# A change to a kernel

A Trainium2 kernel in raw Bass. Each change is traced through the code before it is run; then its result is given, and at the end why.

## The inputs

The reference program's inputs, by name, type and shape:

~~~text
L0_attn_hidden_states: float32 [8, 512, 128]
L0_attn_Wq: float32 [128, 128]
L0_attn_Wk: float32 [128, 128]
L0_attn_Wv: float32 [128, 128]
L0_attn_Wlr: float32 [32, 128]
L0_attn_Wg: float32 [128, 128]
L0_attn_Wo: float32 [128, 128]
L0_attn_cq: float32 [128, 4]
L0_attn_ck: float32 [128, 4]
L0_attn_cv: float32 [128, 4]
L0_attn_W_in_init: float32 [1, 4, 16, 8]
L0_attn_W_out_init: float32 [1, 4, 16, 8]
L0_attn_ln_g: float32 [8]
L0_attn_ln_b: float32 [8]
L0_ffn_W_router: float32 [8, 128]
L0_ffn_W_gate: float32 [8, 512, 128]
L0_ffn_W_up: float32 [8, 512, 128]
L0_ffn_W_down: float32 [8, 128, 512]
L1_attn_in_proj_w: float32 [128, 512]
L1_attn_conv_w: float32 [256, 1, 4]
L1_attn_conv_b: float32 [256]
L1_attn_x_proj_w: float32 [256, 96]
L1_attn_dt_proj_w: float32 [64, 256]
L1_attn_dt_proj_b: float32 [256]
L1_attn_A_log: float32 [256, 16]
L1_attn_D_param: float32 [256]
L1_attn_out_proj_w: float32 [256, 128]
L1_ffn_gate_w: float32 [128, 8]
L1_ffn_gate_b: float32 [8]
L1_ffn_w1: float32 [8, 128, 512]
L1_ffn_b1: float32 [8, 512]
L1_ffn_w2: float32 [8, 512, 128]
L1_ffn_b2: float32 [8, 128]
~~~

## The kernel

This version passes the check below. Parts that the changes do not touch are left out, as marked.

~~~python
from contextlib import ExitStack
import concourse.bass as bass
from concourse import mybir
F32 = mybir.dt.float32
BF16 = mybir.dt.bfloat16
I32 = mybir.dt.int32
U32 = mybir.dt.uint32
ALU = mybir.AluOpType
ACT = mybir.ActivationFunctionType
AX_X = mybir.AxisListType.X
P = 128
B, L, D = 8, 512, 128
T = B * L
NT = T // P
G4 = NT // 4
H, HD, DI, CH = 16, 8, 4, 16
NCH = L // CH
E = 8
F = 512
FC = F // P
CONV = 4
# ... lines 22 to 24 left out
DIN, NS, DTR = 256, 16, 64
GD = DIN // P
# ... lines 27 to 37 left out
def flat(a):
    return a if len(a.shape) == 2 else a.rearrange("p a b -> p (a b)") if len(a.shape) == 3 else a.rearrange("p a b c -> p (a b c)")
class Region:
    def __init__(self, tile):
        self.cols, self.at = flat(tile), 0
    def take(self, *shape):
        n = 1
        for s in shape:
            n *= s
        a = self.cols[:, self.at:self.at + n]
        self.at += n
        assert self.at <= self.cols.shape[1]
        if len(shape) == 2:
            a = a.rearrange("p (a b) -> p a b", a=shape[0])
        if len(shape) == 3:
            a = a.rearrange("p (a b c) -> p a b c", a=shape[0], b=shape[1])
        return a
class Order:
    def __init__(self, eng, sem):
        self.eng, self.sem, self.base, self.n = eng, sem, 0, 0
    def mark(self, ins):
        self.n += 1
        ins.then_inc(self.sem, 1)
        return self.n
    def wait(self, n=None):
        n = self.n if n is None else n
        v = self.base + n
        self.eng.wait_ge(self.sem, v)
# ... lines 66 to 68 left out
    def loop(self, c, first, per):
        self.base, self.n = c * per + first, 0
    def end(self, first, per, trips):
        assert self.n == per, (self.n, per)
        self.base, self.n = first + per * trips, 0
    def total(self):
        return self.base + self.n
def build(nc, d):
    with ExitStack() as ctx:
        def sb(name, shape, dt=F32):
            return ctx.enter_context(nc.sbuf_tensor(name, shape, dt))
        def sem(name):
            return ctx.enter_context(nc.semaphore(name))
        def dram(name, shape):
            return nc.dram_tensor(name, shape, F32).ap()
        qkv_scr = dram("qkv_scr", [3, P, T])
        lr_scr = dram("lr_scr", [2 * H, T])
        o_scr = dram("o_scr", [P, T])
        slots_x = dram("slots_x", [TILES_A * P, D])
# ... lines 88 to 93 stand in the diff
        ones = sb("ones", [P, P])
        iota_e = sb("iota_e", [P, E])
        iota_t = sb("iota_t", [P, TILES_A])
        first_of_e = sb("first_of_e", [P, E, NT])
        x = sb("x", [P, NT, D])
        xn = sb("xn", [P, NT, D])
# ... lines 100 to 103 left out
        wproj = sb("wproj", [P, 4 * P])
# ... lines 105 to 112 left out
        cv = sb("cv", [P, 4, L])
        gateT = sb("gateT", [P, T])
        K = sb("K", [P, HD, L])
        V = sb("V", [P, HD, L])
        Q = sb("Q", [P, HD, L])
        O = sb("O", [P, HD, L])
        nrm = sb("nrm", [P, 2, L])
        LR = sb("LR", [P, 2, L])
# ... lines 121 to 142 left out
        xg, xgT, yg = r.take(TPS, D), r.take(TPS, P), r.take(TPS, D)
        r = Region(xn[:])
        th, hid, hidT = r.take(TPS, F), r.take(TPS, F), r.take(2, F)
        r = Region(cv[:])
        GA, GB, GC, GV = (r.take(DI, HD, CH) for _ in range(4))
        r = Region(x[:])
        LZ = r.take(2, L)
        PK, PV = (r.take(DI, CH, HD) for _ in range(2))
        PQ = r.take(HD, DI, CH)
        SC, CS = r.take(DI * HD, CH + 1), r.take(DI * HD, CH + 1)
        EK, EQ = r.take(DI, CH), r.take(DI, CH)
        r = Region(LZ)
        OP = r.take(DI, HD, CH)
        SI, SA, SV, SD, EA, EB, EC, ED = (r.take(DI, CH) for _ in range(8))
# ... lines 157 to 162 left out
        GR = sb("GR", [P, 4, DI * HD])
        seg = sb("seg", [P, DI * HD, CH + 1])
        r = Region(wg_a[:])
        w_bc1 = r.take(GD, 3 * 2 * NS)
        w_inp, w_x1, w_dt1, w_o1 = r.take(2 * DIN), r.take(GD, DTR), r.take(DIN), r.take(GD, D)
        conv_w1, conv_b1, dt_b1, d_1 = r.take(GD, CONV), r.take(GD), r.take(GD), r.take(GD)
        a_neg, w_rt1, b_rt1, b_e1, b_e2 = r.take(GD, NS), r.take(E), r.take(E), r.take(E, FC), r.take(E * D)
        w_e2_odd, xg1_odd = r.take(FC, D), r.take(CT, D)
        r = Region(wu_a[:])
        w_e1_even, w_e1_odd, w_e2_even, hid1 = r.take(F), r.take(F), r.take(FC, D), r.take(FC, CAP)
        r = Region(wd_a[:])
        xg1_even, xgT1, yg1, dA_far = r.take(CT, D), r.take(CAP), r.take(CT, D), r.take(4, L)
        w_e1, w_e2, xg1 = (w_e1_even, w_e1_odd), (w_e2_even, w_e2_odd), (xg1_even, xg1_odd)
        pick_wide = gateT[0:3 * 2 * NS, :].rearrange("p (r c) -> p r c", c=P)
        pick = flat(cv[:]).bitcast(BF16).rearrange("p (r c) -> p r c", c=P)[0:3 * 2 * NS]
        even_odd = [Region(K[:]), Region(gateT[:])]
        h1, res1, del1, dh1 = ([r.take(GD, L) for r in even_odd] for _ in range(4))
# ... lines 180 to 191 stand in the diff
        s1 = O[:].rearrange("p e t -> p (e t)")
        x_loaded = sem("x_loaded")
        w_loaded = sem("w_loaded")
# ... lines 195 to 198 left out
        dve_order = sem("dve_order")
# ... lines 200 to 271 left out
        inp_ps = sem("inp_ps")
        tap1_first = sem("tap1_first")
        conv1_done = sem("conv1_done")
        h1_ready = sem("h1_ready")
        xd_ps = sem("xd_ps")
        xd_copied = sem("xd_copied")
        dl_ps = sem("dl_ps")
# ... lines 279 to 290 stand in the diff
        e1_loaded = [sem(f"e1_loaded{k}") for k in range(2)]
        moe_ps = sem("moe_ps")
        moe_out = sem("moe_out")
# ... lines 294 to 302 left out
        bc_rest1 = sem("bc_rest1")
        bc_mid = sem("bc_mid")
# ... lines 305 to 314 stand in the diff
        ZEROED = 16 * (TILES_A // 4 + E * CAP // (4 * P))
        def since(eng, s, v):
            if not (isinstance(v, int) and v <= 0):
                eng.wait_ge(s, v)
        def all_rows(eng, row, start=None, end=None):
            row(0, 0, 1, [], False)
            row(1, 1, 2, [(0, 0, 0), (1, 0, 1)], True)
            if start:
                start()
            with eng.Fori(0, (B - 4) // 2) as i:
                if start:
                    start(i)
                row(i * 2 + 2, 0, i * 2 + 3, [(i * 2 + 2, i + 1, 0)], True)
                row(i * 2 + 3, 1, i * 2 + 4, [(i * 2 + 3, i + 1, 1)], True)
            if end:
# ... lines 330 to 341 stand in the diff
                      1: {2: 1, 5: 1, 7: 1, 10: 2, 11: 3, 12: 2, 13: 1, 14: 1, 15: 1},
                      2: {2: 3, 5: 3, 7: 3, 10: 2, 11: 2, 12: 4, 13: 4, 14: 3, 15: 2}}[len(experts)]
            at = sum(v for k, v in counts.items() if k < n)
            return seq[at:at + counts.get(n, 0)], sum(u[4] for u in seq[:at])
        block = ctx.enter_context(nc.Block())
        @block.sync
        def _(sp):
# ... lines 349 to 351 left out
            for dst, src in ((wproj[:], "wproj"), (wlr[:], "wlr"), (wo[:], "wo"),
# ... lines 353 to 357 left out
            def heads_load(b):
                for w, dst in ((1, K), (2, V), (0, Q)):
                    cu = 3 * b + w
                    sp.wait_ge(stored[cu % 4], 16 * (cu // 4 + 1))
                    sp.dma_start(dst[b * H:(b + 1) * H, :, :],
                                 qkv_scr[w].rearrange("(h e) (b t) -> b h e t", h=H, b=B)[b]).then_inc(heads_loaded, 16)
                sp.wait_ge(lr_stored[b % 2], 16 * (b // 2 + 1))
                sp.dma_start(LZ[b * H:(b + 1) * H, :, :],
                             lr_scr.rearrange("(h j) (b t) -> b h j t", h=H, b=B)[b]).then_inc(heads_loaded, 16)
            sp.wait_ge(xn_ready, NT)
            for cu in range(NCU):
                b, w = divmod(cu, 3)
                sp.wait_ge(silu_done, cu + 1)
                sp.dma_start(qkv_scr[w, :, b * L:(b + 1) * L], cv[:, cu % 4, :]).then_inc(stored[cu % 4], 16)
                if w == 0 and b >= 1:
                    sp.wait_ge(lr_copied, b)
                    sp.dma_start(lr_scr[:, (b - 1) * L:b * L], LR[0:2 * H, (b - 1) % 2, :]).then_inc(lr_stored[(b - 1) % 2], 16)
                if w == 2 and b >= 1:
                    heads_load(b - 1)
            sp.wait_ge(lr_copied, B)
            sp.dma_start(lr_scr[:, (B - 1) * L:B * L], LR[0:2 * H, (B - 1) % 2, :]).then_inc(lr_stored[(B - 1) % 2], 16)
            heads_load(B - 1)
# ... lines 380 to 383 left out
            with sp.Fori(0, ROUTED_STEPS - 1) as c:
# ... lines 385 to 399 left out
            for b in range(B):
                sp.dma_start(o_scr.rearrange("(h e) (b t) -> b h e t", h=H, b=B)[b],
                             O[b * H:(b + 1) * H, :, :]).then_inc(o_stored, 16)
            sp.wait_ge(o_stored, 16 * B)
            sp.dma_start(K[:].rearrange("p a b -> p (a b)"), o_scr).then_inc(oT_loaded, 16)
            sp.wait_ge(y_copied, TILES_A + 1)
            for dst, src in ((w_inp, "w_in1"), (flat(w_x1), "w_x1"), (flat(w_bc1), "w_bc1"), (w_dt1[0:DTR, :], "w_dt1"), (flat(w_o1), "w_o1"),
                             (flat(conv_w1), "conv_w1"), (conv_b1, "conv_b1"), (dt_b1, "dt_b1"), (d_1, "d_1"),
                             (flat(a_neg), "a_log"), (w_rt1, "w_rt1"), (b_rt1, "b_rt1"), (flat(b_e1), "b_e1"),
                             (b_e2[0:1, :], "b_e2")):
                src = d[src].partition_broadcast(P).rearrange("p o e -> p (o e)") if src == "b_rt1" else d[src]
                sp.dma_start(dst, src).then_inc(w1_loaded, 16)
            def expert_loads(e, k):
                sp.dma_start(w_e1[k], d["w_e1"][bass.ds(e * P, P), :]).then_inc(e1_loaded[k], 16)
                sp.dma_start(flat(w_e2[k]), d["w_e2"][:, bass.ds(e * FC * D, FC * D)]).then_inc(e1_loaded[k], 16)
                sp.dma_start(xg1[k], slots_x1[bass.ds(e * CAP, CAP), :].rearrange("(i p) c -> p i c", p=P)).then_inc(e1_loaded[k], 16)
# ... lines 416 to 430 stand in the diff
            sp.wait_ge(out_stored, 16 * G4)
        @block.gpsimd
        def _(pool):
            o = Order(pool, pool_order)
            o.mark(pool.memset(ident[:], 0.0))
# ... lines 436 to 438 left out
            o.link(pool.memset(seg[:], 1.0))
            pool.affine_select(out=ident[:], in_=ident[:], compare_op=ALU.not_equal, fill=1.0, base=0,
                               pattern=[[-1, P]], channel_multiplier=1).then_inc(consts_ready, 1)
            pool.affine_select(out=upper[:], in_=ones[:], compare_op=ALU.is_ge, fill=0.0, base=0,
# ... lines 443 to 448 left out
            pool.memset(seg[:, :, 0], 0.0).then_inc(consts_ready, 1)
# ... lines 450 to 458 left out
            def scatter(lo, hi):
                for i in range(lo, hi):
                    for j in range(2):
                        pool.indirect_dma_start(out=slots_x, out_offset=bass.IndirectOffsetOnAxis(ap=sl_put[:, j, i:i + 1], axis=0),
                                                in_=xn[:, i, :], in_offset=None).then_inc(scattered, 16)
# ... lines 464 to 468 left out
            def gather(lo, hi):
                for i in range(lo, hi):
                    for j, dst in enumerate((xn[:], xnT[:].rearrange("p (i c) -> p i c", c=D))):
# ... lines 472 to 493 left out
            for i in range(NT):
                for j in range(2):
                    pool.indirect_dma_start(out=slots_x1, out_offset=bass.IndirectOffsetOnAxis(ap=sl_put[:, j, i:i + 1], axis=0),
                                            in_=xn[:, i, :], in_offset=None, bounds_check=E * CAP - 1,
                                            oob_is_err=False).then_inc(scattered1, 16)
            def delta_sum(r, s, g):
                pool.wait_ge(sp_log, r * GD + (g + 1))
                pool.tensor_tensor(del1[s][:, g, :], del1[s][:, g, :], sp1[:, g, :], ALU.add).then_inc(delta_ready, 1)
            def delta_h(r, s, g):
# ... lines 503 to 527 stand in the diff
                                            in_offset=bass.IndirectOffsetOnAxis(ap=sl_get[:, j, i:i + 1], axis=0)
                                            ).then_inc(y1_gathered, 16)
        @block.tensor
        def _(pe):
            pe.wait_ge(consts_ready, 6)
            def transposes(layer):
                for g in range(G4):
# ... lines 535 to 537 left out
                    for j in range(4):
                        i = 4 * g + j
                        pe.wait_ge(xn_ready, layer * NT + i + 1)
                        t = pe.transpose(ps[:, g % 2, j * P:(j + 1) * P], xn[:, i, :], ident[:])
                    t.then_inc(xnT_ps, 1)
            def router(layer, w):
# ... lines 544 to 549 left out
                pe.matmul(ps[:, 1, 0:NT * E], upper[:], mk, start=True, stop=True).then_inc(ranks_ps, 1)
# ... lines 551 to 553 left out
            for b in range(B):
                rhs = xnT[:, b * L:(b + 1) * L]
                pe.wait_ge(xnT_copied, b + 1)
                for w in range(3):
# ... lines 558 to 560 left out
                    pe.matmul(ps[:, 2 + cu % 4, :], wproj[:, w * P:(w + 1) * P], rhs, start=True, stop=True).then_inc(proj_ps, 1)
# ... lines 562 to 564 left out
                pe.matmul(ps[:, 6, :], wproj[:, 3 * P:4 * P], rhs, start=True, stop=True).then_inc(gate_ps, 1)
# ... lines 566 to 569 left out
            def up(c, k):
# ... lines 571 to 573 left out
                pe.transpose(ps[:, 0, 0:P], xg[:, k, :], ident[:]).then_inc(xg_used, 1)
# ... lines 575 to 647 left out
            def piece(c, half, k, p, part):
                if p == 0:
                    pe.wait_ge(e1_loaded[k], half * 48 + 48)
                if p != 10 or part == 0:
                    since(pe, moe_out, c * PIECES + (2 if p == 2 else 10 if p >= 10 else p - 1))
                bank = ps[:, 6 + p % 2, :]
                if p < 2:
                    for i in range(4 * p, min(4 * p + 4, CT)):
                        m = pe.transpose(bank[:, (i % 4) * P:(i % 4 + 1) * P], xg1[k][:, i, :], ident[:])
                elif p < 10:
# ... lines 658 to 668 left out
            def inner(r, g):
                pe.matmul(ps[:, (6, 7, 7, 6)[g], :], w_inp[:, g * P:(g + 1) * P], xnT[:, bass.ds(r * L, L)], start=True, stop=True).then_inc(inp_ps, 1)
            def low_rank(r, s):
                pe.wait_ge(h1_ready, r * GD + GD)
                for g in range(GD):
                    m = pe.matmul(ps[0:DTR, 6, :], w_x1[:, g, :], h1[s][:, g, :], start=(g == 0), stop=(g == GD - 1))
                m.then_inc(xd_ps, 1)
            def b_and_c(r, s):
                for g in range(GD):
                    m = pe.matmul(ps[0:3 * 2 * NS, 7, :], w_bc1[:, g, :], h1[s][:, g, :], start=(g == 0), stop=(g == GD - 1))
# ... lines 679 to 705 stand in the diff
                    for g in range(GD):
                        m = pe.matmul(ps[:, 4, j * D:(j + 1) * D], h1[s][:, g, j * P:(j + 1) * P], w_o1[:, g, :], start=(g == 0), stop=(g == GD - 1))
                m.then_inc(s1_ps, 1)
# ... lines 709 to 726 stand in the diff
                    if nxt is not None:
                        if n == 0:
                            pe.wait_ge(sp_ready, nxt * GD)
                            since(pe, moe_out, out)
# ... lines 731 to 734 left out
                        if n == 3:
                            pe.wait_ge(conv1_done, nxt * GD + 2)
                            since(pe, moe_out, out - 1)
                            inner(nxt, 2)
                            since(pe, moe_out, out)
# ... lines 740 to 744 left out
                        if n == 6:
                            pe.wait_ge(res_ready, nxt * GD + 1)
                            since(pe, moe_out, out)
                            b_and_c(nxt, t)
                        if n == 8:
                            pe.wait_ge(bc_rest1, nxt + 1)
                            pe.wait_ge(xd_copied, nxt + 1)
                            since(pe, moe_out, out - 1)
                            delta(nxt, 0)
                            since(pe, moe_out, out)
# ... lines 755 to 761 left out
                    if nxt is not None and n == 5:
                        pe.wait_ge(res_ready, nxt * GD + 2)
                        since(pe, moe_out, out + len(now) - 1)
# ... lines 765 to 771 left out
            low_rank(0, 0)
            b_and_c(0, 0)
            pe.wait_ge(xd_copied, 1)
# ... lines 775 to 783 stand in the diff
            o = Order(act, act_order)
            for s in (y_copied, o_copied, o_ps, op_ready):
                act.sem_inc(s, 1)
# ... lines 787 to 790 left out
            for g in range(G4):
                act.wait_ge(xnT_ps, g + 1)
                act.activation(xnT[:, g * 512:(g + 1) * 512], ps[:, g % 2, :], ACT.Copy).then_inc(xnT_copied, 1)
# ... lines 794 to 797 left out
            for cu in range(NCU):
# ... lines 799 to 802 left out
                act.activation(cv[:, cu % 4, :], ps[:, 2 + cu % 4, :], ACT.Copy, scale=taps[:, w, 3:4]).then_inc(tap_first, 1)
                if cu >= 1:
                    silu(cu - 1)
                if w == 2:
                    act.wait_ge(gate_ps, b + 1)
                    act.activation(gateT[:, b * L:(b + 1) * L], ps[:, 6, :], ACT.Copy).then_inc(gate_copied, 1)
# ... lines 809 to 811 left out
                    act.activation(LR[0:2 * H, b % 2, :], ps[0:2 * H, 7, :], ACT.Copy).then_inc(lr_copied, 1)
# ... lines 813 to 815 left out
            act.wait_ge(heads_loaded, 16 * 4 * B)
# ... lines 817 to 827 left out
            act.activation(LR[:], LR[:], ACT.Ln, bias=1.0).then_inc(lr_log, 1)
            act.preload_act_table(ACT.Tanh)
            temper = HD ** -0.5
            def xT(c, k):
                act.wait_ge(xg_used, c * TPS - (FIRST * TPS - k - 1))
                act.activation(xgT[:, k, :], ps[:, 0, 0:P], ACT.Copy).then_inc(xgT_copied, 1)
# ... lines 834 to 836 left out
            def hT(c, k):
# ... lines 838 to 840 left out
                act.activation(hidT[:, k % 2, :], ps[:, 5, :], ACT.Copy).then_inc(hidT_copied, 1)
            def y(c, k):
                act.wait_ge(y_ps, c * TPS - (FIRST * TPS - k - 1))
                act.wait_ge(y_stored[k], c * 16 - (FIRST - 1) * 16)
                act.activation(yg[:, k, :], ps[:, 6, 0:D], ACT.Copy, scale=0.5).then_inc(y_copied, 1)
            def o_copy(c):
                act.wait_ge(o_ps, c + 2)
                act.activation(O[:, :, bass.ds(c * CH, CH)], ps[:, 7, 0:HD * CH].rearrange("p (d l) -> p d l", d=HD), ACT.Copy).then_inc(o_copied, 1)
# ... lines 849 to 893 left out
            act.activation(V[:], O[:], ACT.Square).then_inc(o_squared, 1)
# ... lines 895 to 903 left out
            for g in range(G4):
                act.wait_ge(xnT_ps, G4 + g + 1)
                act.activation(xnT[:, g * 512:(g + 1) * 512], ps[:, g % 2, :], ACT.Copy).then_inc(xnT_copied, 1)
            o.link(act.activation(a_neg, a_neg, ACT.Exp))
            o.link(act.activation(a_neg, a_neg, ACT.Copy, scale=-1.0))
            act.wait_ge(logits_ready, 2)
            act.activation(lg, lg, ACT.Exp).then_inc(probs_ready, 1)
            def piece(c, p):
                if p == 0:
                    since(act, moe_out, c * PIECES)
                    o.mark(act.activation(b_e1_now[:], b_e1[:, bass.ds(c, 1), :].rearrange("p a b -> p (a b)"), ACT.Copy))
# ... lines 915 to 918 left out
                if p < 2:
                    w = min(4, CT - 4 * p) * P
                    i = act.activation(xgT1[:, 4 * p * P:4 * p * P + w], bank[:, 0:w], ACT.Copy)
                elif p < 10:
# ... lines 923 to 925 left out
                else:
# ... lines 927 to 929 left out
                    i = act.activation(yg1[:, 4 * (p - 10):4 * (p - 10) + w, :], bank[:, 0:w * D].rearrange("p (i c) -> p i c", c=D), ACT.Copy)
                i.then_inc(moe_out, 1)
            act.wait_ge(pick_order, 4)
            act.activation(pick, pick_wide, ACT.Copy).then_inc(pick_ready, 1)
            def taps1(r, s):
                for g in range(GD):
                    act.wait_ge(inp_ps, r * (2 * GD) + (g + 1))
                    act.activation(h1[s][:, g, :], ps[:, 6 + g, :], ACT.Identity, scale=conv_w1[:, g, 3:4], bias=conv_b1[:, g:g + 1]).then_inc(tap1_first, 1)
            def silus(r, s):
                for g in range(GD):
                    act.wait_ge(inp_ps, r * (2 * GD) + (GD + g + 1))
                    act.activation(res1[s][:, g, :], ps[:, 7 - g, :], ACT.Silu).then_inc(res_ready, 1)
                for g in range(GD):
                    act.wait_ge(conv1_done, r * GD + (g + 1))
                    act.activation(h1[s][:, g, :], h1[s][:, g, :], ACT.Silu).then_inc(h1_ready, 1)
            def xd_copy(r, s):
                act.wait_ge(xd_ps, r + 1)
# ... lines 947 to 952 stand in the diff
                act.activation(bc_parts[s][0:2 * 2 * NS], bc_rest[0:2 * 2 * NS, :], ACT.Copy).then_inc(bc_mid, 1)
            def part_lo(r, s):
                act.wait_ge(bc_rest2, r + 1)
                act.activation(bc_parts[s][0:2 * NS], bc_rest[0:2 * NS, :], ACT.Copy).then_inc(bc_lo, 1)
# ... lines 957 to 969 left out
            def decays(c, s, n):
                if n == 0:
                    act.wait_ge(delta_ready, c * GD + GD)
                for g in range(GD):
                    k = GD * n + g
                    since(act, scanned, c * (GD * NS) + (k - 7))
                    act.activation(dA(k), del1[s][:, g, :], ACT.Exp, scale=a_neg[:, g, n:n + 1]).then_inc(dA_ready, 1)
            def row(c, s, nxt, experts, shared):
                t = 1 - s
                for n in range(NS):
                    if n + 2 < NS:
# ... lines 981 to 991 stand in the diff
                            taps1(nxt, t)
                        if n == 4:
                            silus(nxt, t)
                        if n == 6:
                            xd_copy(nxt, t)
                        if n == 7:
                            part_hi(nxt, t)
                        if n == 8:
                            part_mid(nxt, t)
                        if n == 9:
                            part_lo(nxt, t)
                            softplus_parts(nxt, t)
                        if n == 10:
                            softplus_exp(nxt, t)
                            softplus_log(nxt, t)
                    for e, _half, _k, p, whole in pieces_at(n, experts)[0]:
                        if whole:
                            piece(e, p)
            def s1_copy(c):
                act.wait_ge(s1_ps, c + 1)
                act.activation(s1[:, bass.ds(c * L, L)], ps[:, 4, :], ACT.Copy).then_inc(s1_copied, 1)
# ... lines 1013 to 1023 left out
            PER_B = 2
            base = 0
            def pairs(i=None):
                nonlocal base
                if i is None:
                    base = o.total()
# ... lines 1030 to 1038 left out
        def _(dve):
            o = Order(dve, dve_order)
            tt = dve.tensor_tensor
            def layernorm(layer):
# ... lines 1043 to 1051 left out
                for i in range(NT):
                    dve.tensor_scalar(xn[:, i, :], x[:, i, :], mv[:, i, 0:1], rstd[:, i:i + 1], ALU.subtract, ALU.mult).then_inc(xn_ready, 1)
# ... lines 1054 to 1137 left out
            dve.wait_ge(heads_loaded, 16 * 4 * B)
# ... lines 1139 to 1300 left out
            PER_R, PER_P = 50, 47
            for lo, hi, routed in ((0, FIRST, False), (FIRST, AFTER, True), (AFTER, NCH - 1, False)):
                first, per = o.total(), PER_R if routed else PER_P
# ... lines 1304 to 1313 left out
            tt(O[:], O[:], bc(nrm[:, 0, :], 1, HD), ALU.subtract).then_inc(o_centred, 1)
# ... lines 1315 to 1319 left out
            tt(O[:], O[:], bc(nrm[:, 0, :], 1, HD), ALU.mult).then_inc(o_ready, 1)
            def combine(g, y1, y2):
                r = lambda a: flat(a)[:, g * 512:(g + 1) * 512].rearrange("p (i c) -> p i c", c=D)
# ... lines 1323 to 1327 left out
            for g in range(G4):
                combine(g, xn[:], xnT[:])
# ... lines 1330 to 1334 left out
            for g in range(G4):
                v = flat(xn[:])[:, g * 512:(g + 1) * 512]
# ... lines 1337 to 1347 left out
            def conv1(r, s, g):
                dve.wait_ge(tap1_first, r * GD + (g + 1))
                for sh in (1, 2, 3):
                    i = dve.scalar_tensor_tensor(h1[s][:, g, sh:L], ps[:, 6 + g, 0:L - sh], conv_w1[:, g, 3 - sh:4 - sh],
                                                 h1[s][:, g, sh:L], ALU.mult, ALU.add)
# ... lines 1353 to 1356 left out
            def rest1(r, s):
                dve.wait_ge(bc_hi, r + 1)
                tt(bc_rest[0:2 * 2 * NS, :], ps[0:2 * 2 * NS, 7, :], bc_parts[s][0:2 * 2 * NS], ALU.subtract).then_inc(bc_rest1, 1)
            def rest2(r, s):
# ... lines 1361 to 1373 stand in the diff
            def delta_sum(r, s, g):
                dve.wait_ge(sp_log, r * GD + (g + 1))
                tt(del1[s][:, g, :], del1[s][:, g, :], sp1[:, g, :], ALU.add).then_inc(delta_ready, 1)
            def delta_h(r, s, g):
                dve.wait_ge(delta_ready, r * GD + (g + 1))
                tt(dh1[s][:, g, :], del1[s][:, g, :], h1[s][:, g, :], ALU.mult).then_inc(dh_ready, 1)
# ... lines 1380 to 1390 stand in the diff
                def scan(n, g):
                    k = GD * n + g
# ... lines 1393 to 1403 stand in the diff
                    inject(n, 1)
# ... lines 1405 to 1424 stand in the diff
                            conv1(nxt, t, n - 1)
                        if n == 7:
# ... lines 1427 to 1436 stand in the diff
            rest2(0, 0)
            for g in range(GD):
                delta_sum(0, 0, g)
            for g in range(GD):
                delta_h(0, 0, g)
            PER_B = 2 * (3 * GD + NS)
            base = 0
            def pairs(i=None):
                nonlocal base
                if i is None:
                    base = o.total()
                else:
                    o.loop(i, base, PER_B)
            all_rows(dve, row, pairs, lambda: o.end(base, PER_B, (B - 4) // 2))
            finish(B - 1, 1)
            dve.wait_ge(y1_gathered, 16 * 2 * NT)
            dve.wait_ge(s1_copied, B)
            for g in range(G4):
                combine(g, xn[:], xnT[:])
            for g in range(G4):
                v = flat(xn[:])[:, g * 512:(g + 1) * 512]
# ... lines 1458 to 1461 left out
def host(inputs):
# ... lines 1463 to 1467 left out
    r["wproj"] = c(np.concatenate([a[f"L0_attn_W{n}"].T for n in "qkvg"], axis=1))
# ... lines 1469 to 1472 left out
    st = np.concatenate([a[n][0].transpose(1, 0, 2).reshape(H, DI * HD) for n in ("L0_attn_W_in_init", "L0_attn_W_out_init")], axis=1)
    r["state0"] = c(np.tile(st, (B, 1)))
# ... lines 1475 to 1480 left out
    for n, k in (("w_x1", "x_proj_w"), ("w_o1", "out_proj_w"), ("conv_w1", "conv_w"), ("conv_b1", "conv_b"),
                 ("dt_b1", "dt_proj_b"), ("d_1", "D_param"), ("a_log", "A_log")):
# ... lines 1483 to 1506 left out
~~~

## The check

Each version is built for the chip and then run in the instruction-level simulator with its race detector on. The run must end, and the outputs must be finite and agree with the reference within bounds. A version can fail by a data race, a semaphore race, a deadlock, NaN or inf, wrong values, a read of memory that it has not written, or a refusal by the build. The simulator fills memory that was never written with NaN and refuses most reads of bytes that still belong to an earlier tile.

## Change 1, to the kernel above

~~~diff
--- before.py
+++ after.py
@@ -88,6 +88,7 @@
         slots_y = dram("slots_y", [TILES_A * P, D])
         slots_x1 = dram("slots_x1", [E * CAP, D])
         slots_y1 = dram("slots_y1", [E * CAP, D])
+        c_scr = dram("c_scr", [2 * 4, 4 * L])
         ps = ctx.enter_context(nc.psum_tensor("ps", [P, 8, 512], F32))
         ident = sb("ident", [P, P])
         upper = sb("upper", [P, P])
@@ -180,12 +181,17 @@
         r = Region(V[:])
         xd1, dA_near, sp1, bc_rest = r.take(L), r.take(4, L), r.take(GD, L), r.take(L)
         r = Region(Q[:])
-        dBu, st_g1, yc_g0, yc_g1 = (r.take(2, L) for _ in range(4))
+        st_g1, yc_g0, yo_g1 = r.take(2, L), r.take(4, L), r.take(2, L)
         r = Region(nrm[:])
         bc_parts = [r.take(L // 2).bitcast(BF16)[0:3 * 2 * NS] for _ in range(2)]
-        st_g0 = r.take(L)
-        c_row = LR[:]
-        y_sum = wproj[:], flat(seg[:])[:, 0:L]
+        ye_g1 = r.take(L)
+        st_g0 = LR[:]
+        yo_g1 = yo_g1[:, 0, :], yo_g1[:, 1, :], flat(seg[:])[:, 0:L]
+        c_keep = wproj[0:2 * NS, :]
+        c_first = O[:].rearrange("p e t -> p (e t)").rearrange("p (n t) -> p n t", t=L)
+        c_later = xn[:].rearrange("p i c -> p (i c)").rearrange("p (n t) -> p n t", t=L)
+        def c_rows(c):
+            return c_first if isinstance(c, int) and c == 0 else c_later
         def dA(k):
             return (dA_near, dA_far)[k // 4 % 2][:, k % 4, :]
         b_e1_now = sb("b_e1_now", [P, FC])
@@ -279,12 +285,16 @@
         sp_ready = sem("sp_ready")
         delta_ready = sem("delta_ready")
         b_ps = sem("b_ps")
-        c_ps = sem("c_ps")
         b_used = sem("b_used")
         dA_ready = sem("dA_ready")
         scanned = sem("scanned")
         yc_ready = sem("yc_ready")
-        yc_used = sem("yc_used")
+        c_kept = sem("c_kept")
+        c_stored = sem("c_stored")
+        c_loaded = [sem(f"c_loaded{k}") for k in range(2)]
+        y_paired = sem("y_paired")
+        y0_used = sem("y0_used")
+        y1_used = sem("y1_used")
         yt_ready = sem("yt_ready")
         s1_ps = sem("s1_ps")
         s1_copied = sem("s1_copied")
@@ -305,10 +315,7 @@
         bc_rest2 = sem("bc_rest2")
         bc_lo = sem("bc_lo")
         dh_ready = sem("dh_ready")
-        c_copied = sem("c_copied")
         yc_g1_ready = sem("yc_g1_ready")
-        yc_g1_own = sem("yc_g1_own")
-        y_added = sem("y_added")
         N_W1 = 14
         PIECES = 12
         NCU = 3 * B
@@ -330,12 +337,11 @@
                 end()
             row(B - 2, 0, B - 1, [(E - 2, E // 2 - 1, 0), (E - 1, E // 2 - 1, 1)], True)
             row(B - 1, 1, None, [], False)
-        def group1_done(c, n):
-            if n < 0:
-                return group1_done(c - 1, n + NS)
-            if isinstance(c, int) and c in (0, B - 1):
-                return yc_g1_own, (NS if c else 0) + n + 1
-            return yc_g1_ready, (c - 1) * NS + (n + 1)
+        UNITS = NS // 2 + 1
+        def unit_ready(c, u):
+            if u < UNITS - 2:
+                return y_paired, c * (UNITS - 2) + (u + 1)
+            return yc_g1_ready, c * NS + (u + NS - UNITS + 1)
         def pieces_at(n, experts):
             seq = [(*e, p, part) for e in experts for p in range(PIECES) for part in ((0, 1) if p == 10 else (1,))]
             counts = {0: {},
@@ -416,15 +422,45 @@
             def expert_store(e):
                 sp.wait_ge(moe_out, e * PIECES + PIECES)
                 sp.dma_start(slots_y1[bass.ds(e * CAP, CAP), :].rearrange("(i p) c -> p i c", p=P), yg1).then_inc(y1_stored, 16)
+            def c_store(r, s):
+                sp.wait_ge(c_kept, r * 16 + 16)
+                sp.dma_start(c_scr[4 * s:4 * s + 4, :].rearrange("q (n t) -> (q n) t", t=L), c_keep[NS:2 * NS, :]).then_inc(c_stored, 16)
+            def c_load(c, s, q):
+                since(sp, yc_g1_ready, c * NS + (4 * q - 4))
+                if q == 0:
+                    sp.wait_ge(c_stored, c * 16 + 16)
+                sp.dma_start(c_rows(c)[:, 4 * (q % 2):4 * (q % 2) + 4, :].rearrange("p n t -> p (n t)"),
+                             c_scr[4 * s + q:4 * s + q + 1, :].partition_broadcast(P).rearrange("p o t -> p (o t)")).then_inc(c_loaded[q % 2], 16)
+            def row(c, s, nxt, store=None, load=None, store2=None, load2=None):
+                t = 1 - s
+                if store is not None:
+                    expert_store(store)
+                if load is not None:
+                    expert_loads(load, t)
+                c_load(c, s, 2)
+                c_load(c, s, 3)
+                if nxt is not None:
+                    c_store(nxt, t)
+                if store2 is not None:
+                    expert_store(store2)
+                if load2 is not None:
+                    expert_loads(load2, 0)
+                if nxt is not None:
+                    c_load(nxt, t, 0)
+                    c_load(nxt, t, 1)
+            c_store(0, 0)
+            c_load(0, 0, 0)
+            c_load(0, 0, 1)
             sp.wait_ge(scattered1, 16 * 2 * NT)
             for k in range(2):
                 expert_loads(k, k)
-            with sp.Fori(0, E // 2 - 1) as i:
-                for k in range(2):
-                    expert_store(i * 2 + k)
-                    expert_loads(i * 2 + (k + 2), k)
-            for k in range(2):
-                expert_store(E - 2 + k)
+            row(0, 0, 1)
+            row(1, 1, 2, store2=0, load2=2)
+            with sp.Fori(0, (B - 4) // 2) as i:
+                row(i * 2 + 2, 0, i * 2 + 3, store=i * 2 + 1, load=i * 2 + 3)
+                row(i * 2 + 3, 1, i * 2 + 4, store=i * 2 + 2, load=i * 2 + 4)
+            row(B - 2, 0, B - 1, store=E - 3, load=E - 1, store2=E - 2)
+            row(B - 1, 1, None, store=E - 1)
             for g in range(G4):
                 sp.wait_ge(out_ready, g + 1)
                 sp.dma_start(d["out"].rearrange("(i p) c -> p i c", p=P)[:, 4 * g:4 * g + 4, :], x[:, 4 * g:4 * g + 4, :]).then_inc(out_stored, 16)
@@ -503,25 +539,34 @@
                 pool.wait_ge(delta_ready, r * GD + (g + 1))
                 pool.tensor_tensor(dh1[s][:, g, :], del1[s][:, g, :], h1[s][:, g, :], ALU.mult).then_inc(dh_ready, 1)
             def row(c, s, nxt, experts, shared):
-                if not shared:
-                    return
                 for n in range(NS):
+                    if n % 4 == 0:
+                        pool.wait_ge(c_loaded[n // 4 % 2], c * 32 + (n // 8 * 16 + 16))
+                    cn = c_rows(c)[:, n % 8, :]
+                    pool.wait_ge(scanned, c * (GD * NS) + (GD * n + 1))
+                    since(pool, y0_used, c * NS + (n - 3))
+                    pool.tensor_tensor(yc_g0[:, n % 4, :], st_g0[:, n % 2, :], cn, ALU.mult).then_inc(yc_ready, 1)
+                    u = n // 2 if n < NS - 2 else n - NS + UNITS
+                    whole = n % 2 or n >= NS - 2
+                    y = yo_g1[u % 3] if whole else ye_g1
                     pool.wait_ge(scanned, c * (GD * NS) + (GD * n + 2))
-                    pool.wait_ge(c_copied, (c - 1) * NS + (n + 1))
-                    since(pool, y_added, (c - 1) * (NS - 1) + max(n - 2, 0))
-                    y = y_sum[s] if n == 0 else yc_g1[:, n % 2, :]
-                    pool.tensor_tensor(y, st_g1[:, n % 2, :], c_row[:, n % 2, :], ALU.mult).then_inc(yc_g1_ready, 1)
-                    if n >= 1:
-                        pool.wait_ge(yc_g1_ready, (c - 1) * NS + (n + 1))
-                        since(pool, y_added, (c - 1) * (NS - 1) + (n - 1))
-                        pool.tensor_tensor(y_sum[s], y_sum[s], y, ALU.add).then_inc(y_added, 1)
-                    if n in (11, 12):
-                        delta_sum(nxt, 1 - s, n - 11)
-                    if n in (13, 14):
-                        delta_h(nxt, 1 - s, n - 13)
+                    if whole:
+                        since(pool, y1_used, c * UNITS + (u - 2))
+                    else:
+                        since(pool, y_paired, c * (UNITS - 2) + u)
+                    pool.tensor_tensor(y, st_g1[:, n % 2, :], cn, ALU.mult).then_inc(yc_g1_ready, 1)
+                    if n % 2 and n < NS - 2:
+                        pool.wait_ge(yc_g1_ready, c * NS + (n + 1))
+                        pool.tensor_tensor(y, y, ye_g1, ALU.add).then_inc(y_paired, 1)
+                    if nxt is not None:
+                        if n in (11, 12):
+                            delta_sum(nxt, 1 - s, n - 11)
+                        if n in (13, 14):
+                            delta_h(nxt, 1 - s, n - 13)
             all_rows(pool, row)
             pool.wait_ge(y1_stored, 16 * (E + 1))
             pool.wait_ge(inp_ps, B * 2 * GD)
+            pool.wait_ge(yc_g1_ready, B * NS)
             for i in range(NT):
                 for j, dst in enumerate((xn[:], xnT[:].rearrange("p (i c) -> p i c", c=D))):
                     pool.indirect_dma_start(out=dst[:, i, :], out_offset=None, in_=slots_y1,
@@ -679,27 +724,23 @@
                 m.then_inc(bc_in_ps, 1)
             def delta(r, g):
                 pe.matmul(ps[:, 7 - g, :], w_dt1[0:DTR, g * P:(g + 1) * P], xd1[0:DTR, :], start=True, stop=True).then_inc(dl_ps, 1)
-            def spread(c, s, n, both):
+            def spread(c, s, n):
                 if n == 0:
                     pe.wait_ge(bc_lo, c + 1)
                 since(pe, b_used, c * NS + (n - 1))
                 pe.matmul(ps[:, 2 + n % 2, :], pick[:, n, :], bc_parts[s], start=True, stop=True).then_inc(b_ps, 1)
-                since(pe, yc_ready, c * NS + (n - 1))
-                if both:
-                    pe.wait_ge(*group1_done(c, n - 2))
-                pe.matmul(ps[:, n % 2, :], pick[:, NS + n, :], bc_parts[s], start=True, stop=True).then_inc(c_ps, 1)
-            def accumulate(c, n):
-                if n == 0 and not (isinstance(c, int) and c == 0):
-                    pe.wait_ge(s1_copied, c)
-                shared = not (isinstance(c, int) and c in (0, B - 1))
+            def sum_g0(c, n):
+                if n == 0:
+                    since(pe, s1_copied, c)
                 pe.wait_ge(yc_ready, c * NS + (n + 1))
-                m = pe.matmul(ps[:, 4, :], ident[:], yc_g0[:, n % 2, :], start=(n == 0), stop=(n == NS - 1))
-                if shared:
-                    m.then_inc(yc_used, 2)
-                    return
-                m.then_inc(yc_used, 1)
-                pe.wait_ge(*group1_done(c, n))
-                pe.matmul(ps[:, 5, :], ident[:], yc_g1[:, n % 2, :], start=(n == 0), stop=(n == NS - 1)).then_inc(yc_used, 1)
+                pe.matmul(ps[:, 4, :], ident[:], yc_g0[:, n % 4, :], start=(n == 0), stop=(n == NS - 1)).then_inc(y0_used, 1)
+            def sum_g1(c, u):
+                pe.wait_ge(*unit_ready(c, u))
+                pe.matmul(ps[:, 5, :], ident[:], yo_g1[u % 3], start=(u == 0), stop=(u == UNITS - 1)).then_inc(y1_used, 1)
+            def last_sums(c, n):
+                for u in ((UNITS - 3, UNITS - 2), (UNITS - 1,))[n]:
+                    sum_g1(c, u)
+                sum_g0(c, NS - 2 + n)
             def out_proj(c, s):
                 pe.wait_ge(yt_ready, c * GD + GD)
                 for j in range(4):
@@ -709,18 +750,21 @@
             def row(c, s, nxt, experts, shared):
                 first = isinstance(c, int) and c == 0
                 t = 1 - s
-                second = isinstance(c, int) and c == 1
+                g0_at = {4: (0, 1), 5: (2, 3), **{n: (n - 2,) for n in range(6, NS)}}
+                g1_at = {n: n // 2 - 2 for n in range(4, NS, 2)}
                 for n in range(NS):
                     if n < NS - 1:
-                        spread(c, s, n + 1, n >= 1 and not shared or n == 0 and second)
+                        spread(c, s, n + 1)
                     elif nxt is not None:
-                        spread(nxt, t, 0, not shared)
-                    if n >= 1:
-                        if n == 1 and not first:
-                            out_proj(c - 1, t)
-                        accumulate(c, n - 1)
-                    elif not first:
-                        accumulate(c - 1, NS - 1)
+                        spread(nxt, t, 0)
+                    if n < 2 and not first:
+                        last_sums(c - 1, n)
+                    if n == 3 and not first:
+                        out_proj(c - 1, t)
+                    if n in g1_at:
+                        sum_g1(c, g1_at[n])
+                    for m in g0_at.get(n, ()):
+                        sum_g0(c, m)
                     now, at = pieces_at(n, experts)
                     out = experts[0][0] * PIECES + at if experts else 0
                     frees = ()
@@ -775,9 +819,10 @@
             pe.wait_ge(bc_rest1, 1)
             delta(0, 0)
             delta(0, 1)
-            spread(0, 0, 0, False)
+            spread(0, 0, 0)
             all_rows(pe, row)
-            accumulate(B - 1, NS - 1)
+            for n in range(2):
+                last_sums(B - 1, n)
             out_proj(B - 1, 1)
         @block.scalar
         def _(act):
@@ -947,6 +992,8 @@
                 act.activation(xd1[0:DTR, :], ps[0:DTR, 6, :], ACT.Copy).then_inc(xd_copied, 1)
             def part_hi(r, s):
                 act.wait_ge(bc_in_ps, r + 1)
+                since(act, c_stored, r * 16)
+                act.activation(c_keep, ps[0:2 * NS, 7, :], ACT.Copy).then_inc(c_kept, 16)
                 act.activation(bc_parts[s], ps[0:3 * 2 * NS, 7, :], ACT.Copy).then_inc(bc_hi, 1)
             def part_mid(r, s):
                 act.wait_ge(bc_rest1, r + 1)
@@ -981,11 +1028,7 @@
                         decays(c, s, n + 2)
                     elif nxt is not None:
                         decays(nxt, t, n + 2 - NS)
-                    if shared:
-                        act.wait_ge(c_ps, c * NS + (n + 1))
-                        since(act, yc_g1_ready, (c - 1) * NS + (n - 1))
-                        act.activation(c_row[:, n % 2, :], ps[:, n % 2, :], ACT.Copy).then_inc(c_copied, 1)
-                    if n == 1 and not (isinstance(c, int) and c == 0):
+                    if n == 4 and not (isinstance(c, int) and c == 0):
                         s1_copy(c - 1)
                     if nxt is not None:
                         if n == 1:
@@ -1361,13 +1404,10 @@
                 dve.wait_ge(bc_mid, r + 1)
                 tt(bc_rest[0:2 * NS, :], bc_rest[0:2 * NS, :], bc_parts[s][0:2 * NS], ALU.subtract).then_inc(bc_rest2, 1)
             def finish(c, s):
-                dve.wait_ge(yc_used, (c + 1) * (GD * NS))
+                dve.wait_ge(y1_used, c * UNITS + UNITS)
+                dve.wait_ge(y0_used, c * NS + NS)
                 for g in range(GD):
-                    total = ps[:, 4 + g, :]
-                    if g == 1 and not (isinstance(c, int) and c in (0, B - 1)):
-                        dve.wait_ge(y_added, c * (NS - 1))
-                        total = y_sum[s]
-                    o.mark(dve.scalar_tensor_tensor(h1[s][:, g, :], h1[s][:, g, :], d_1[:, g:g + 1], total, ALU.mult, ALU.add))
+                    o.mark(dve.scalar_tensor_tensor(h1[s][:, g, :], h1[s][:, g, :], d_1[:, g:g + 1], ps[:, 4 + g, :], ALU.mult, ALU.add))
                 for g in range(GD):
                     o.wait(o.n - 1 + g)
                     tt(h1[s][:, g, :], h1[s][:, g, :], res1[s][:, g, :], ALU.mult).then_inc(yt_ready, 1)
@@ -1380,11 +1420,12 @@
             def row(c, s, nxt, experts, shared):
                 t = 1 - s
                 first = isinstance(c, int) and c == 0
-                st = lambda n, g: st_g1[:, n % 2, :] if g else st_g0
+                st = lambda n, g: (st_g0, st_g1)[g][:, n % 2, :]
+                dBu = lambda g: ps[:, g, :]
                 def inject(n, g):
                     dve.wait_ge(b_ps, c * NS + (n + 1))
                     since(dve, scanned, c * (GD * NS) + (GD * (n - 1) + g + 1))
-                    i = tt(dBu[:, g, :], dh1[s][:, g, :], ps[:, 2 + n % 2, :], ALU.mult)
+                    i = tt(dBu(g), dh1[s][:, g, :], ps[:, 2 + n % 2, :], ALU.mult)
                     if g == 0:
                         return o.mark(i)
                     i.then_inc(b_used, 1)
@@ -1393,11 +1434,8 @@
                     dve.wait_ge(dA_ready, c * (GD * NS) + (k + 1))
                     if g:
                         dve.wait_ge(b_used, c * NS + (n + 1))
-                        if n >= 2 or not first:
-                            dve.wait_ge(*group1_done(c, n - 2))
-                    else:
-                        since(dve, yc_ready, c * NS + n)
-                    dve.tensor_tensor_scan(st(n, g), dA(k), dBu[:, g, :], 0.0, ALU.mult, ALU.add).then_inc(scanned, 1)
+                    since(dve, (yc_ready, yc_g1_ready)[g], c * NS + (n - 1))
+                    dve.tensor_tensor_scan(st(n, g), dA(k), dBu(g), 0.0, ALU.mult, ALU.add).then_inc(scanned, 1)
                 dve.wait_ge(dh_ready, c * GD + GD)
                 for n in range(NS):
                     injected = inject(n, 0)
@@ -1405,20 +1443,7 @@
                     o.wait(injected)
                     scan(n, 0)
                     scan(n, 1)
-                    dve.wait_ge(scanned, c * (GD * NS) + (GD * n + 1))
-                    if shared:
-                        dve.wait_ge(c_copied, (c - 1) * NS + (n + 1))
-                    else:
-                        dve.wait_ge(c_ps, c * NS + (n + 1))
-                    since(dve, yc_used, c * (GD * NS) + (GD * (n - 2) + 1))
-                    tt(yc_g0[:, n % 2, :], st_g0, ps[:, n % 2, :], ALU.mult).then_inc(yc_ready, 1)
-                    if not shared:
-                        dve.wait_ge(scanned, c * (GD * NS) + (GD * n + 2))
-                        since(dve, yc_used, c * (GD * NS) + (GD * (n - 2) + 2))
-                        if n == 0 and not first:
-                            dve.wait_ge(y_added, (c - 1) * (NS - 1))
-                        tt(yc_g1[:, n % 2, :], st(n, 1), ps[:, n % 2, :], ALU.mult).then_inc(yc_g1_own, 1)
-                    if n == 0 and not first:
+                    if n == 1 and not first:
                         finish(c - 1, t)
                     if nxt is not None:
                         if n in (1, 2):
@@ -1427,10 +1452,6 @@
                             rest1(nxt, t)
                         if n == 8:
                             rest2(nxt, t)
-                        if not shared and n in (11, 12):
-                            delta_sum(nxt, t, n - 11)
-                        if not shared and n in (13, 14):
-                            delta_h(nxt, t, n - 13)
             for g in range(GD):
                 conv1(0, 0, g)
             rest1(0, 0)
~~~

### Trace

1. Hunks in order.
 - DRAM: `c_scr` [8, 2048] is new.
 - Views: `Q` now holds `st_g1` 2L, `yc_g0` 4L, `yo_g1` 2L. `nrm` gains `ye_g1`, `st_g0` is `LR`, the third `yo_g1` is `seg`, `c_keep` is `wproj[0:32]`, and the C rows go to `O` (row 0) or `xn` (later rows).
 - Semaphores: `c_ps`, `yc_used`, `c_copied`, `yc_g1_own`, `y_added` go. `c_kept`, `c_stored`, `c_loaded[2]`, `y_paired`, `y0_used`, `y1_used` come.
 - `unit_ready` replaces `group1_done`, with UNITS = 9.
 - SP: C goes through DRAM and the expert loads are laid out by row.
 - Pool: both multiplies by C, pair adds, and the deltas in every row.
 - PE: `spread` does B only; `sum_g0` and `sum_g1` accumulate; `out_proj` moves from n=1 to n=3.
 - ACT: `c_keep` copy added, C copies removed, `s1_copy` moves from n=1 to n=4.
 - DVE: `dBu` moves to banks 0 and 1; `finish` moves from the n=0 trip to n=1.

2. Sizes. `Q` has 8·512 = 4096 columns, and 2L+4L+2L = 8L fills it. `nrm` has 1024, and 256+256+512 = 1024. `seg` has 32·17 = 544 ≥ 512. `c_rows` is 8·512 = 4096, which fits `O` and `xn`. No SBUF grows.

3. Operands. `inject` writes fp32 into bank g from one SBUF and one PSUM input; the scan reads one PSUM input. The Trainium skill's PSUM page allows one PSUM tensor input to VectorE and 4-byte writes, so both are legal. Pool touches only `st_*`, C rows, `yc_g0`, `yo_g1`, `ye_g1`, all in SBUF. Legal.

4. C path. `part_hi` copies `ps[0:32, 7]`, and rows 16..31 are taken as C, as `pick[:, NS + n, :]` did. `c_store` writes them as 4 DRAM rows of 4·512. `c_load` q=0 waits `c_stored, c*16+16`, so the bytes are written first. `c_keep` is rewritten only after `since(act, c_stored, r * 16)`. In `c_scr`, half s is rewritten for row r after SP has passed `c_load(r-1, ., 3)`, which needs `yc_g1_ready` at (r-1)·16+8, so row r-2 has been consumed. Closed.

5. `c_loaded` counts: q=0,2 go to [0] and q=1,3 to [1]. Pool at n=0,4,8,12 of row 2 waits [0]≥80, [1]≥80, [0]≥96, [1]≥96. Can two loads on one semaphore be in flight? q=2 waits `yc_g1_ready` c·16+4, which follows Pool's wait for q=0. The next q=0 waits (c+1)·16-4, after n=11, which follows the wait for q=2. No. `xn` is first overwritten for row 1, after SP's `scattered1` wait. `O` in row 0 is rewritten by `s1_copy(0)` only after `finish(0)`, behind all sums of row 0.

6. Pool rings. `yo_g1[u % 3]`: unit u waits `y1_used` c·9+u-2, so unit u-3 is summed; 9 is a multiple of 3, so row edges agree. Unit 0 of row 1 waits 7, meaning unit 6 of row 0, slot 0. `ye_g1` at n=2 waits `y_paired` c·7+1, the add of n=1. `yc_g0[n % 4]` waits `y0_used` c·16+n-3. `unit_ready` for u=7 gives c·16+15, and for u=8 c·16+16. All agree.

7. Could PE and Pool wait on each other? Pool n=4 of row c needs `sum_g0(c, 0)`, at PE n=4. PE n=3 waits `yt_ready` from DVE n=1, which needs Pool only through n=15 of row c-1 and PE's `last_sums` at n=0 and 1. `sum_g0(c, 0)` waits `s1_copied`, made by ACT at n=4, whose decay k=13 needs only `scanned` c·32+6. No cycle there.

8. Expert order on SP: row 1 stores 0 and loads 2 into k=0. Row 2 stores 1 and loads 3 into k=1; rows 3 to 5 continue. Row 6 stores 5, loads 7, stores 6. Row 7 stores 7. Each load follows the store of the expert that held its half. Closed.

9. The moved calls have neighbours. In row c, `t = 1 - s`, and both row c-1 and row c+1 use `h1[t]`. Readers for c-1: `finish(c - 1, t)` on DVE reads and rewrites `h1[s][:, g, :]`, then `out_proj(c - 1, t)` on PE reads it as weights. Writer for c+1: `taps1(nxt, t)` on ACT, under `if n == 1:`, writes `h1[s][:, g, :]` after only `act.wait_ge(inp_ps, r * (2 * GD) + (g + 1))`. What keeps that write behind the two readers?

10. Before the change, ACT at n=1 ran `s1_copy(c - 1)` first, whose `act.wait_ge(s1_ps, c + 1)` waited for `out_proj(c - 1)`; that waits `yt_ready`, thus `finish`. ACT then reached `taps1` in program order. Now the `s1_copy` stands at n=4, three trips after `taps1`. That wait no longer covers it.

11. Does `inp_ps` cover it instead? `inner(nxt, 0)` and `inner(nxt, 1)` have their call lines left out (731 to 734). They must precede the n=3 block, because that block waits `conv1_done, nxt * GD + 2`, which needs both taps. `out_proj(c - 1, t)` now runs at the top of n=3. The hidden lines stand under the n=0 test or a later one before n=3, so PE issues these matmuls ahead of `out_proj`; their increments say nothing of it.

12. Does some ACT wait cover it? At n=0 and n=1 `decays` handles n+2 = 2 and 3, k=4..7, waiting `scanned` up to c·32+0: all scans of row c-1. `finish(c - 1)` comes later, after DVE's scans 0 and 1 of row c. DVE's own order, `finish` before `conv1` at n=1, does not hold ACT back. `sp_ready` at nxt·GD belongs to the softplus of row c.

13. Concrete trip: row 1, t=0, nxt=2. ACT waits `inp_ps` ≥ 9 and 10 and writes `h1[0]`. DVE at n=1 still has `finish(0, 0)` to read `h1[0]` times `d_1`, and PE at n=3 to read it in `out_proj(0, 0)`. No semaphore orders the ACT write after either. `res1[t]` is safe: `silus` runs at n=4 after `s1_copy`.

14. Forecast: the counters and rings hold, but the `s1_copy` move removed the only order between `taps1(nxt, t)` and the previous row's users of `h1[t]`. The race detector should report it first in row 1; wrong values would follow only if it did not.

Verdict before the run: it fails with a data race (chance of passing: 5 in 100).

### Result

The version failed with a data race.

~~~text
RaceCondition: Single-core race (core 0)
READ(K) without proper synchronization with prior op WRITE(K) which is Activation instruction #695, but this READ is only synchronized with Activation instructions through #690.
Prior Instruction I-5098 : ACT Activation wait:S[inp_ps]>=9 out=[dt.float32@K_set:[[4096, 128], [1, 512]]] in=[dt.float32@ps_set+3072:[[4096, 128], [1, 512]], dt.float32@wg_a_set+1352:[[4096, 128], [1, 1]], dt.float32@wg_a_set+1347:[[4096, 128], [1, 1]], 0] func=ActivationFunctionType.Identity  update:S[tap1_first]++1
Current Instruction I-7844 : DVE TensorScalarPtr wait:S[y0_used]>=16 out=[dt.float32@K_set:[[4096, 128], [1, 512]]] in=[dt.float32@K_set:[[4096, 128], [1, 512]], dt.float32@wg_a_set+1356:[[4096, 128], [1, 1]], dt.float32@ps_set+2048:[[4096, 128], [1, 512]]] op0=AluOpType.mult reverse0=False op1=AluOpType.add reverse1=False apply_transpose=False is_tensor_scalar_addr=False is_scalar_tensor_tensor=True is_tensor_tensor_scan=False negate_second_output=False  update:S[dve_order]++1
~~~

## Trying a fix

Steps 9 to 13 found it: ACT #695, `inp_ps` >= 9, is `taps1(2, 0)` writing `h1[0]` in K; the DVE instruction with `y0_used` >= 16 is `finish(0, 0)` reading it. The repair tried here orders both old readers before `taps1`, without `out_proj` waiting for later DVE trips.

~~~diff
--- before.py
+++ after.py
@@ -760,5 +760,5 @@
                     if n < 2 and not first:
                         last_sums(c - 1, n)
-                    if n == 3 and not first:
+                    if n == 2 and not first:
                         out_proj(c - 1, t)
                     if n in g1_at:
@@ -1029,5 +1029,5 @@
                     elif nxt is not None:
                         decays(nxt, t, n + 2 - NS)
-                    if n == 4 and not (isinstance(c, int) and c == 0):
+                    if n == 1 and not (isinstance(c, int) and c == 0):
                         s1_copy(c - 1)
                     if nxt is not None:
~~~

`s1_copy` again waits `s1_ps` before `taps1`, covering `out_proj` and, through `yt_ready`, `finish`. Restoring it alone would deadlock: `out_proj` at n=3 stands behind PE's wait for `b_used` c·16+3, and DVE sits in `conv1` at n=1. At n=2 `spread` waits only c·16+2, incremented before `finish`. Counts and space stay the same. A later fault hidden by this one remains the main risk. Chance of passing: 84 in 100.

The patched version passed the check.

The pass bears out that the restored wait orders `taps1` behind both old readers; the patched version was not run on a chip. It cures the fault and gives up the later `s1_copy` and one of two trips by which `out_proj` moved. ACT now meets at n=1 a wait that PE satisfies only at n=2. The deadlock forecast for restoring `s1_copy` alone follows from the printed waits but was not run, and neither moved line was tested alone.

## Why change 1 failed

A buffer whose last readers run on other engines may be rewritten only behind waits that cover those readers, directly or through a chain of other waits. Before the change `s1_copy(c - 1)` at n=1 supplied it for `h1[t]`: its wait on `s1_ps` stood behind `out_proj(c - 1, t)`, whose `yt_ready` stood behind `finish`.

A chip could return wrong values: the Trainium skill's overview page calls unsynced access by independent engines a real hazard. The taps could replace activations still needed, or be overwritten by `finish` (not run).

The trace in hindsight. Steps 9 to 13 decided it. Two lists are loose: step 1 puts the deltas in every row, but the last row, whose `nxt` is None, has none; and step 3 leaves out `del1`, `sp1`, `h1` and `dh1`, which Pool also touches and which are in SBUF too.

Step 11 rested partly on the left-out call lines of `inner(nxt, 0)` and `inner(nxt, 1)`; the printed `conv1_done` wait supports it. The failing result settles that no left-out ACT wait orders that write against `finish`. It does not show the second conflict, with `out_proj(0, 0)`, which the message leaves unnamed; the restored `s1_ps` wait covers that read as well.

The patch leaves alone the C path, the Pool rings and the expert order of steps 4, 5, 6 and 8, so its pass supports those closures in the simulator. Step 7 reasoned with `out_proj` at n=3 and `s1_copy` at n=4; the pass shows no deadlock with them at n=2 and n=1, and says nothing of the old places.

To carry over. When a call that contains a wait is moved later on an engine, list the reads and writes on that engine which it used to precede, and find for each another wait, direct or through a chain, that covers the earlier accesses it conflicts with, such as the last readers of a reused buffer or the writer of bytes that are read. Before moving the call back, check that what it waits for can still be reached by then on the other engines.
